# First raw-Bass version of a full pre-LN GNN layer: node projections, edge gather and message, windowed segment sum, update with second LayerNorm

A Trainium2 kernel in raw Bass, reviewed for correctness before it was run.

## The reference

~~~python
import numpy as np
import jax
import jax.numpy as jnp
def _softmax(x, axis=-1):
    return jax.nn.softmax(x, axis=axis)
def _gelu(x):
    return jax.nn.gelu(x, approximate=True)
def _silu(x):
    return jax.nn.silu(x)
def _sigmoid(x):
    return jax.nn.sigmoid(x)
def _layernorm(x, axis=-1, eps=1e-05):
    m = jnp.mean(x, axis=axis, keepdims=True)
    v = jnp.var(x, axis=axis, keepdims=True)
    return (x - m) / jnp.sqrt(v + eps)
def _scatter_add(tgt, idx, src, axis=0):
    return tgt.at[idx].add(src)
def _segment_sum(src, seg, n):
    return jax.ops.segment_sum(src, seg, n)
kernel_name = 'mk_gnn_preln_d1_gnn_r8_f166b4'
def setup_inputs(seed: int=0):
    np.random.seed(seed)
    _w = jnp.asarray
    def _rec_inputs():
        import jax
        import jax.numpy as jnp
        _gk = jax.random.key(seed)
        x = -0.000202 + 1 * jax.random.normal(jax.random.fold_in(_gk, 1), (12500, 64), jnp.float32)
        src = jax.random.randint(jax.random.fold_in(_gk, 2), (400000,), 0, 12500, jnp.int32)
        dst = jnp.minimum((12500 * jax.random.uniform(jax.random.fold_in(_gk, 3), (400000,)) ** 2.0).astype(jnp.int32), 99999)
        _o = jnp.argsort(dst, stable=True)
        src = src[_o]
        dst = dst[_o]
        edge_attr_16 = 0.000283511 + 1.00007 * jax.random.normal(jax.random.fold_in(_gk, 11), (400000, 16), jnp.float32)
        return (x, src, dst, edge_attr_16)
    x, src, dst, edge_attr_16 = _rec_inputs()
    def _L0_gnn_setup():
        import jax, jax.numpy as jnp
        import numpy as np
        N_NODES = 12500
        N_EDGES = 150000
        HIDDEN = 64
        EDGE_DIM = 16
        LN_EPS = 1e-06
        key = jax.random.key(seed)
        ks = jax.random.split(key, 10)
        node_features = jax.random.normal(ks[0], (N_NODES, HIDDEN), dtype=jnp.float32)
        edge_index = jax.random.randint(ks[1], (2, N_EDGES), 0, N_NODES, dtype=jnp.int64)
        edge_features = jax.random.normal(ks[2], (N_EDGES, EDGE_DIM), dtype=jnp.float32)
        s1 = 1.0 / np.sqrt(HIDDEN + EDGE_DIM)
        W1 = jax.random.normal(ks[3], (HIDDEN + EDGE_DIM, HIDDEN), dtype=jnp.float32) * s1
        b1 = jnp.zeros((HIDDEN,), dtype=jnp.float32)
        s2 = 1.0 / np.sqrt(HIDDEN)
        W2 = jax.random.normal(ks[4], (HIDDEN, HIDDEN), dtype=jnp.float32) * s2
        b2 = jnp.zeros((HIDDEN,), dtype=jnp.float32)
        s3 = 1.0 / np.sqrt(2 * HIDDEN)
        W3 = jax.random.normal(ks[5], (2 * HIDDEN, HIDDEN), dtype=jnp.float32) * s3
        b3 = jnp.zeros((HIDDEN,), dtype=jnp.float32)
        ln_scale = jnp.ones((HIDDEN,), dtype=jnp.float32)
        ln_bias = jnp.zeros((HIDDEN,), dtype=jnp.float32)
        return {'node_features': node_features, 'edge_features': edge_features, 'edge_index': edge_index, 'W1': W1, 'b1': b1, 'W2': W2, 'b2': b2, 'W3': W3, 'b3': b3, 'ln_scale': ln_scale, 'ln_bias': ln_bias}
    _L0_gnn_all = _L0_gnn_setup()
    _L0_gnn_in = {k: v for k, v in _L0_gnn_all.items() if k in ('W1', 'b1', 'W2', 'b2', 'W3', 'b3', 'ln_scale', 'ln_bias')}
    del _L0_gnn_all
    return {'x': x, 'src': src, 'dst': dst, 'edge_attr_16': edge_attr_16, 'L0_gnn_W1': _L0_gnn_in['W1'], 'L0_gnn_b1': _L0_gnn_in['b1'], 'L0_gnn_W2': _L0_gnn_in['W2'], 'L0_gnn_b2': _L0_gnn_in['b2'], 'L0_gnn_W3': _L0_gnn_in['W3'], 'L0_gnn_b3': _L0_gnn_in['b3'], 'L0_gnn_ln_scale': _L0_gnn_in['ln_scale'], 'L0_gnn_ln_bias': _L0_gnn_in['ln_bias']}
def reference(x, src, dst, edge_attr_16, L0_gnn_W1, L0_gnn_b1, L0_gnn_W2, L0_gnn_b2, L0_gnn_W3, L0_gnn_b3, L0_gnn_ln_scale, L0_gnn_ln_bias):
    import jax
    import jax.numpy as jnp
    def _L0_gnn_ref(node_features, edge_features, edge_index, W1, b1, W2, b2, W3, b3, ln_scale, ln_bias):
        import jax, jax.numpy as jnp
        import numpy as np
        N_NODES = 12500
        N_EDGES = 150000
        HIDDEN = 64
        EDGE_DIM = 16
        LN_EPS = 1e-06
        src, dst = (edge_index[0], edge_index[1])
        src_feat = node_features[src]
        msg = jnp.concatenate([src_feat, edge_features], axis=-1)
        msg = jax.nn.gelu(msg @ W1 + b1)
        msg = msg @ W2 + b2
        agg = jax.ops.segment_sum(msg, dst, num_segments=node_features.shape[0])
        upd = jnp.concatenate([node_features, agg], axis=-1)
        h = upd @ W3 + b3
        mu = jnp.mean(h, axis=-1, keepdims=True)
        var = jnp.mean(jnp.square(h - mu), axis=-1, keepdims=True)
        h = (h - mu) * jax.lax.rsqrt(var + LN_EPS) * ln_scale + ln_bias
        h = jax.nn.gelu(h)
        return h + node_features
    edge_index = jnp.stack([src, dst])
    h = jnp.maximum(_layernorm(x, axis=-1), 0.0)
    x = x + _L0_gnn_ref(h, edge_attr_16, edge_index, L0_gnn_W1, L0_gnn_b1, L0_gnn_W2, L0_gnn_b2, L0_gnn_W3, L0_gnn_b3, L0_gnn_ln_scale, L0_gnn_ln_bias)
    return x
_drawn_inputs = setup_inputs
def setup_inputs(seed=0):
    import zlib
    import numpy as np
    out = dict(_drawn_inputs(seed))
    spreads = {'L0_gnn_b1': (0.0, 0.1),
     'L0_gnn_b2': (0.0, 0.1),
     'L0_gnn_b3': (0.0, 0.773),
     'L0_gnn_ln_scale': (1.0, 0.2),
     'L0_gnn_ln_bias': (0.0, 0.1)}
    factors = {}
    for name, (base, spread) in spreads.items():
        noise = np.random.default_rng([zlib.crc32(name.encode()), seed]).standard_normal(out[name].shape)
        drawn = base * np.exp(spread * noise) if base else spread * noise
        out[name] = jnp.asarray(drawn.astype(out[name].dtype))
    for name, factor in factors.items():
        out[name] = (out[name] * factor).astype(out[name].dtype)
    return out
~~~

## The kernel

A first version; none has passed the check yet.

The kernel runs the whole layer on five hand-synchronised engines. It normalises the 12500 nodes, projects them once into a DRAM table `h @ W1[0:H]`, gathers table rows per edge, adds the edge term and applies GELU. Messages are summed by sorted destination with one-hot matmuls over 64-wide windows. `W2`, `b2` and the lower half of `W3` are folded into one matrix `w_agg`, and column-centred weights remove the mean step of the second LayerNorm.

~~~python
from contextlib import ExitStack
import concourse.bass as bass
from concourse import mybir
F32 = mybir.dt.float32
I32 = mybir.dt.int32
ALU = mybir.AluOpType
ACT = mybir.ActivationFunctionType
AX = mybir.AxisListType
P = 128
T = 5
SLOTS = 5
W = 64
NP = 125
MAIN_P = 120
PAIRS = 5
UNIT = 4
UNITS = 5
BANK = 512
LN1_EPS = 1e-5
LN2_EPS = 1e-6
def gnn_layer(nc, x, src_t, dst_t, edge_t, w1, b1, w2_t, b2, w3, b3, ln_scale, ln_bias, out):
    N, H = x.shape
    NCH, KE, _ = edge_t.shape
    D = KE // T
    NT = NCH * T
    ROUNDS = NCH // SLOTS
    NJ = N // NP
    BJ = 2 * PAIRS
    NB = NJ // BJ
    FJ = UNIT * UNITS
    FB = NJ // FJ
    Q = max(d for d in range(1, P + 1) if NCH % d == 0)
    QS = NCH // Q
    SHIFT = W.bit_length() - 1
    assert NCH % SLOTS == 0 and NJ % (2 * BJ) == 0 and NJ % FJ == 0 and QS <= 8 and NCH <= 2 * BANK
    table = nc.dram_tensor("table", (N, H), F32, kind="Internal").ap()
    x_v = x.rearrange("(p j) h -> p (j h)", p=NP)
    table_v = table.rearrange("(p j) h -> p (j h)", p=NP)
    out_v = out.rearrange("(p j) h -> p (j h)", p=NP)
    parts = [(0, MAIN_P), (MAIN_P, NP)]
    with ExitStack() as ctx:
        def sb(name, shape, dt=F32):
            return ctx.enter_context(nc.sbuf_tensor(name, shape, dt))
        def sem(name):
            return ctx.enter_context(nc.semaphore(name))
        xr = sb("xr", [NP, NJ * H])
        hq = sb("hq", [NP, NJ * H])
        h_blk = sb("h_blk", [NP, 2, BJ * H])
        hT = sb("hT", [P, 2, PAIRS, NP])
        t_blk = sb("t_blk", [NP, 2, BJ * H])
        sq = sb("sq", [NP, 2, BJ * H])
        mean = sb("mean", [NP, NJ])
        total = sb("total", [NP, NJ])
        var = sb("var", [NP, NJ])
        std = sb("std", [NP, NJ])
        rstd = sb("rstd", [NP, NJ])
        w_edge = sb("w_edge", [KE + 1, T * H])
        w_node = sb("w_node", [P, 4 * H])
        w3a = sb("w3a", [2 * H, H])
        w3b = sb("w3b", [H, H])
        w3c = sb("w3c", [2 * H, H])
        w3bc = sb("w3bc", [H, H])
        w2b = sb("w2b", [H, H + 1])
        w_agg = sb("w_agg", [H + 1, H])
        wsum = sb("wsum", [P, 4])
        b3_row = sb("b3_row", [NP, H])
        b3_c = sb("b3_c", [NP, H])
        scale_row = sb("scale_row", [NP, H])
        bias_row = sb("bias_row", [NP, H])
        eps = sb("eps", [NP, 2])
        ident = sb("ident", [P, P])
        iota = sb("iota", [P, W])
        ones = sb("ones", [1, P])
        src_all = sb("src_all", [P, NT + SLOTS * T], I32)
        dst_all = sb("dst_all", [P, NT], I32)
        rel = dst_all[:].bitcast(F32)
        idx = sb("idx", [P, SLOTS, T], I32)
        edge = sb("edge", [KE + 1, SLOTS, P])
        rows = sb("rows", [P, SLOTS, T * H])
        msg = sb("msg", [P, T, H + 1])
        hot = sb("hot", [P, T, W])
        sums = sb("sums", [H + 1, N + W])
        lo_p = sb("lo_p", [P, NCH])
        hi_p = sb("hi_p", [P, NCH])
        lo_q = sb("lo_q", [Q, QS])
        hi_q = sb("hi_q", [Q, QS])
        span_q = sb("span_q", [Q, QS], I32)
        shift_q = sb("shift_q", [Q, QS], I32)
        count_q = sb("count_q", [Q, QS])
        lo_row = sb("lo_row", [1, NCH])
        count_row = sb("count_row", [1, NCH])
        zero_row = sb("zero_row", [1, NCH])
        base_tab = sb("base_tab", [1, NCH], I32)
        first_tab = sb("first_tab", [1, NCH + 1], I32)
        agg_in = sb("agg_in", [H + 1, UNITS, UNIT, NP])
        psum = ctx.enter_context(nc.psum_tensor("psum", [P, 8 * BANK], F32))
        def bank(b, n=1):
            return psum[:, b * BANK:(b + n) * BANK]
        ps_hT = bank(0, 2).rearrange("p (i n) -> p i n", n=P)
        ps_out = [bank(2, 3).rearrange("p (i n) -> p i n", n=4 * H), bank(5, 3).rearrange("p (i n) -> p i n", n=4 * H)]
        ps_lo = bank(2, 2).rearrange("p (i n) -> p i n", n=P)
        ps_hi = bank(4, 2).rearrange("p (i n) -> p i n", n=P)
        ps_base = bank(6, 2)
        ps_edge = bank(0)
        ps_seg = bank(1)
        ps_wagg = bank(0)
        ps_upd = [bank(2 + u) for u in range(UNITS)]
        x_landed = [sem(f"x_landed{s}") for s in range(2)]
        w_landed, dst_landed, src_landed = sem("w_landed"), sem("dst_landed"), sem("src_landed")
        table_stored = [sem(f"table_stored{s}") for s in range(2)]
        edge_landed = [sem(f"edge_landed{s}") for s in range(SLOTS)]
        rows_landed = [sem(f"rows_landed{s}") for s in range(SLOTS)]
        ranges_landed, out_stored = sem("ranges_landed"), sem("out_stored")
        filled, consts, w_step, w_scaled = sem("filled"), sem("consts"), sem("w_step"), sem("w_scaled")
        summed, averaged, centred, squared = sem("summed"), sem("averaged"), sem("centred"), sem("squared")
        var_ready, std_ready, rstd_ready, h_ready, r_ready = (
            sem("var_ready"), sem("std_ready"), sem("rstd_ready"), sem("h_ready"), sem("r_ready"))
        turned, turned_copied, node_out, t_copied, q_copied = (
            sem("turned"), sem("turned_copied"), sem("node_out"), sem("t_copied"), sem("q_copied"))
        wagg_ready, wagg_copied = sem("wagg_ready"), sem("wagg_copied")
        ends_ready, ends_turned, range_step, base_spread, tables_ready = (
            sem("ends_ready"), sem("ends_turned"), sem("range_step"), sem("base_spread"), sem("tables_ready"))
        idx_ready, u_ready, z_ready, msg_ready = sem("idx_ready"), sem("u_ready"), sem("z_ready"), sem("msg_ready")
        hot_ready, rel_moved, seg_ready, sums_added = (
            sem("hot_ready"), sem("rel_moved"), sem("seg_ready"), sem("sums_added"))
        agg_copied, upd_ready, y_ready, y_squared, var2_ready, std2_ready, rstd2_ready = (
            sem("agg_copied"), sem("upd_ready"), sem("y_ready"), sem("y_squared"), sem("var2_ready"),
            sem("std2_ready"), sem("rstd2_ready"))
        normed, gelu_ready, result_ready = sem("normed"), sem("gelu_ready"), sem("result_ready")
        weights = [(w3a[0:H, :], w3[0:H, :]), (w3a[H:2 * H, :], w3[0:H, :]), (w3b[:], w3[H:2 * H, :]),
                   (w2b[:, 0:H], w2_t), (w2b[:, H:H + 1], b2.rearrange("(k a) -> k a", a=1)),
                   (w_node[0:H, 0:H], w1[0:H, :]), (w_node[H:2 * H, H:2 * H], w1[0:H, :])]
        for t in range(T):
            weights.append((w_edge[t * D:(t + 1) * D, t * H:(t + 1) * H], w1[H:H + D, :]))
            weights.append((w_edge[KE:KE + 1, t * H:(t + 1) * H], b1.rearrange("(a h) -> a h", a=1)))
        for tile, vec in ((b3_row, b3), (scale_row, ln_scale), (bias_row, ln_bias)):
            weights.append((tile[:], vec.rearrange("(a h) -> a h", a=1).broadcast_to([NP, H])))
        W_LANDED = 16 * len(weights)
        def block_cols(b):
            return bass.ds(b * (BJ * H), BJ * H)
        def unit_cols(g):
            return bass.ds(g * (UNIT * H), UNIT * H)
        def final_cols(i):
            return bass.ds(i * (FJ * H), FJ * H)
        def over_h(vec, n):
            return vec.rearrange("p (j a) -> p j a", a=1).broadcast_to([NP, n, H])
        def over_j(row, n):
            return row.rearrange("p (a h) -> p a h", a=1).broadcast_to([NP, n, H])
        def by_node(cols):
            return cols.rearrange("p (j h) -> p j h", h=H)
        block = ctx.enter_context(nc.Block())
        @block.sync
        def _(sp):
            def load_edges(chunk, k):
                sp.dma_start(edge[0:KE, k, :], edge_t[chunk]).then_inc(edge_landed[k], 16)
            for b in range(NB):
                for lo, hi in parts:
                    cols = slice(b * BJ * H, (b + 1) * BJ * H)
                    sp.dma_start(xr[lo:hi, cols], x_v[lo:hi, cols]).then_inc(x_landed[b % 2], 16)
            sp.wait_ge(filled, 1)
            for k in range(SLOTS):
                load_edges(k, k)
            with sp.Fori(0, NB // 2) as i:
                for s in range(2):
                    b = 2 * i + s
                    sp.wait_ge(t_copied, b + 1)
                    for lo, hi in parts:
                        sp.dma_start(table_v[lo:hi, block_cols(b)],
                                     t_blk[lo:hi, s, :]).then_inc(table_stored[s], 16)
            sp.wait_ge(range_step, 5)
            sp.dma_start(lo_row[:].rearrange("a (q s) -> a q s", q=Q), lo_q[:]).then_inc(ranges_landed, 16)
            sp.dma_start(count_row[:].rearrange("a (q s) -> a q s", q=Q), count_q[:]).then_inc(ranges_landed, 16)
            with sp.Fori(0, ROUNDS - 1) as i:
                for k in range(SLOTS):
                    c = i * SLOTS + k
                    sp.wait_ge(u_ready, c + 1)
                    load_edges(c + SLOTS, k)
            with sp.Fori(0, FB) as i:
                sp.wait_ge(result_ready, i + 1)
                for lo, hi in parts:
                    sp.dma_start(out_v[lo:hi, final_cols(i)], xr[lo:hi, final_cols(i)]).then_inc(out_stored, 16)
            sp.wait_ge(out_stored, 16 * 2 * FB)
        @block.gpsimd
        def _(pool):
            nc.gpsimd.memset(edge[:], 1.0).then_inc(filled, 1)
            nc.gpsimd.memset(w_edge[:], 0.0).then_inc(filled, 1)
            nc.gpsimd.memset(w_node[:], 0.0).then_inc(filled, 1)
            nc.gpsimd.memset(eps[:, 0:1], LN1_EPS).then_inc(filled, 1)
            nc.gpsimd.memset(eps[:, 1:2], LN2_EPS).then_inc(filled, 1)
            nc.gpsimd.memset(src_all[:, NT:NT + SLOTS * T], 0).then_inc(filled, 1)
            nc.gpsimd.memset(ident[:], 0.0).then_inc(consts, 1)
            pool.wait_ge(consts, 1)
            nc.gpsimd.affine_select(out=ident[:], in_=ident[:], compare_op=ALU.not_equal, fill=1.0, base=0,
                                    pattern=[[-1, P]], channel_multiplier=1).then_inc(consts, 1)
            nc.gpsimd.iota(iota[:], pattern=[[1, W]], base=0, channel_multiplier=0,
                           allow_small_or_imprecise_dtypes=True).then_inc(consts, 1)
            nc.gpsimd.memset(ones[:], 1.0).then_inc(consts, 1)
            nc.gpsimd.memset(zero_row[:], 0.0).then_inc(consts, 1)
            nc.gpsimd.memset(first_tab[:, 0:1], 0).then_inc(consts, 1)
            nc.gpsimd.memset(msg[:, :, H:H + 1], 1.0).then_inc(consts, 1)
            nc.gpsimd.memset(sums[:], 0.0).then_inc(consts, 1)
            with pool.Fori(0, NB // 2) as i:
                for s in range(2):
                    b = 2 * i + s
                    pool.wait_ge(h_ready, b + 1)
                    nc.gpsimd.tensor_tensor(xr[:, block_cols(b)], xr[:, block_cols(b)], h_blk[:, s, :],
                                            ALU.add).then_inc(r_ready, 1)
            for s in range(2):
                pool.wait_ge(table_stored[s], 16 * 2 * (NB // 2))
            with pool.Fori(0, ROUNDS) as i:
                for k in range(SLOTS):
                    c = i * SLOTS + k
                    pool.wait_ge(idx_ready, c + 1)
                    for t in range(T):
                        nc.gpsimd.indirect_dma_start(
                            out=rows[:, k, t * H:(t + 1) * H], out_offset=None, in_=table,
                            in_offset=bass.IndirectOffsetOnAxis(ap=idx[:, k, t:t + 1], axis=0),
                        ).then_inc(rows_landed[k], 16)
            with pool.Fori(0, FB) as i:
                pool.wait_ge(gelu_ready, i + 1)
                nc.gpsimd.tensor_tensor(xr[:, final_cols(i)], hq[:, final_cols(i)], xr[:, final_cols(i)],
                                        ALU.add).then_inc(result_ready, 1)
        @block.scalar
        def _(act):
            act.dma_start(dst_all[:], dst_t).then_inc(dst_landed, 16)
            act.dma_start(src_all[:, 0:NT], src_t).then_inc(src_landed, 16)
            act.wait_ge(filled, 3)
            for tile, source in weights:
                act.dma_start(tile, source).then_inc(w_landed, 16)
            with act.Fori(0, NB // 2) as i:
                for s in range(2):
                    b = 2 * i + s
                    act.wait_ge(centred, b + 1)
                    nc.scalar.activation(sq[:, s, :], hq[:, block_cols(b)], ACT.Square).then_inc(squared, 1)
            act.wait_ge(var_ready, NB)
            act.wait_ge(filled, 5)
            nc.scalar.activation(std[:], var[:], ACT.Sqrt, bias=eps[:, 0:1], scale=1.0 / H).then_inc(std_ready, 1)
            def node_copies(i, first):
                for s in range(2):
                    b = 2 * i + s
                    act.wait_ge(turned, b + 1)
                    nc.scalar.copy(hT[:, s, :, :], ps_hT[:, 0:PAIRS, 0:NP]).then_inc(turned_copied, 1)
                    act.wait_ge(node_out, b + 1)
                    if not first:
                        act.wait_ge(table_stored[s], 16 * 2 * i)
                    nc.scalar.copy(t_blk[:, s, :].rearrange("p (i n) -> p i n", n=2 * H),
                                   ps_out[s][0:NP, 0:PAIRS, 0:2 * H]).then_inc(t_copied, 1)
            node_copies(0, True)
            with act.Fori(1, NB // 2) as i:
                node_copies(i, False)
            act.wait_ge(wagg_ready, 1)
            nc.scalar.copy(w_agg[:], ps_wagg[0:H + 1, 0:H]).then_inc(wagg_copied, 1)
            act.wait_ge(src_landed, 16)
            act.wait_ge(filled, 6)
            for k in range(SLOTS):
                nc.scalar.copy(idx[:, k, :], src_all[:, k * T:(k + 1) * T]).then_inc(idx_ready, 1)
            act.wait_ge(consts, 7)
            with act.Fori(0, ROUNDS) as i:
                for k in range(SLOTS):
                    c = i * SLOTS + k
                    act.wait_ge(z_ready, c + 1)
                    nc.scalar.activation(msg[:, :, 0:H], rows[:, k, :].rearrange("p (t h) -> p t h", h=H),
                                         ACT.Gelu_apprx_tanh).then_inc(msg_ready, 1)
                    act.wait_ge(msg_ready, c + 1)
                    nc.scalar.copy(idx[:, k, :], src_all[:, bass.ds((c + SLOTS) * T, T)]).then_inc(idx_ready, 1)
            windows = act.value_load(first_tab[0:1, NCH:NCH + 1], min_val=NCH, max_val=1 << 20)
            act.wait_ge(sums_added, windows)
            sums_v = sums[:, 0:N].rearrange("k (p j) -> k j p", p=NP)
            def update_copies(i, first):
                for u in range(UNITS):
                    g = i * UNITS + u
                    if not first:
                        act.wait_ge(upd_ready, g - UNITS + 1)
                    nc.scalar.copy(agg_in[:, u, :, :], sums_v[:, bass.ds(g * UNIT, UNIT), :]).then_inc(agg_copied, 1)
                act.wait_ge(y_ready, (i + 1) * UNITS)
                nc.scalar.activation(sq[:].rearrange("p s n -> p (s n)"), hq[:, final_cols(i)],
                                     ACT.Square).then_inc(y_squared, 1)
            update_copies(0, True)
            with act.Fori(1, FB) as i:
                update_copies(i, False)
            act.wait_ge(var2_ready, FB)
            nc.scalar.activation(std[:], var[:], ACT.Sqrt, bias=eps[:, 1:2], scale=1.0 / H).then_inc(std2_ready, 1)
            with act.Fori(0, FB) as i:
                act.wait_ge(normed, 3 * i + 3)
                nc.scalar.activation(hq[:, final_cols(i)], hq[:, final_cols(i)],
                                     ACT.Gelu_apprx_tanh).then_inc(gelu_ready, 1)
        @block.tensor
        def _(pe):
            pe.wait_ge(w_step, 6)
            nc.tensor.matmul(ps_wagg[0:H + 1, 0:H], w2b[:], w3bc[:], start=True, stop=True).then_inc(wagg_ready, 1)
            pe.wait_ge(wagg_copied, 1)
            pe.wait_ge(consts, 2)
            pe.wait_ge(w_landed, W_LANDED)
            def node_products(i, first):
                for s in range(2):
                    b = 2 * i + s
                    pe.wait_ge(h_ready, b + 1)
                    for q in range(PAIRS):
                        last = nc.tensor.transpose(ps_hT[:, q, 0:NP], h_blk[:, s, q * 2 * H:(q + 1) * 2 * H],
                                                   ident[0:NP, 0:NP])
                    last.then_inc(turned, 1)
                    pe.wait_ge(turned_copied, b + 1)
                    if not first:
                        pe.wait_ge(t_copied, b - 1)
                        pe.wait_ge(q_copied, b - 1)
                    for q in range(PAIRS):
                        last = nc.tensor.matmul(ps_out[s][0:NP, q, :], hT[:, s, q, :], w_node[:],
                                                start=True, stop=True)
                    last.then_inc(node_out, 1)
            node_products(0, True)
            with pe.Fori(1, NB // 2) as i:
                node_products(i, False)
            pe.wait_ge(t_copied, NB)
            pe.wait_ge(q_copied, NB)
            pe.wait_ge(ends_ready, 2)
            for ends, ps in ((lo_p, ps_lo), (hi_p, ps_hi)):
                by_slot = ends[:].rearrange("p (q s) -> p s q", s=QS)
                for s in range(QS):
                    last = nc.tensor.transpose(ps[0:Q, s, :], by_slot[:, s, :], ident[:])
            last.then_inc(ends_turned, 1)
            pe.wait_ge(ranges_landed, 32)
            pe.wait_ge(consts, 4)
            for n in range(0, NCH, BANK):
                m = min(BANK, NCH - n)
                last = nc.tensor.matmul(ps_base[:, n:n + m], ones[:], lo_row[:, n:n + m], start=True, stop=True)
            last.then_inc(base_spread, 1)
            pe.wait_ge(tables_ready, 1)
            with pe.Fori(0, ROUNDS) as i:
                for k in range(SLOTS):
                    c = i * SLOTS + k
                    pe.wait_ge(edge_landed[k], 16 * i + 16)
                    nc.tensor.matmul(ps_edge[:, 0:T * H], edge[:, k, :], w_edge[:],
                                     start=True, stop=True).then_inc(u_ready, 1)
                    first = pe.value_load(first_tab[0:1, bass.ds(c, 1)], min_val=0, max_val=1 << 20)
                    end = pe.value_load(first_tab[0:1, bass.ds(c + 1, 1)], min_val=1, max_val=1 << 20)
                    pe.wait_ge(msg_ready, c + 1)
                    with pe.Fori(first, end) as w:
                        pe.wait_ge(hot_ready, w + 1)
                        for t in range(T):
                            last = nc.tensor.matmul(ps_seg[0:H + 1, 0:W], msg[:, t, :], hot[:, t, :],
                                                    start=(t == 0), stop=(t == T - 1))
                        last.then_inc(seg_ready, 1)
            def updates(i, first):
                for u in range(UNITS):
                    g = i * UNITS + u
                    pe.wait_ge(agg_copied, g + 1)
                    if not first:
                        pe.wait_ge(y_ready, g - UNITS + 1)
                    for j in range(UNIT):
                        last = nc.tensor.matmul(ps_upd[u][0:NP, j * H:(j + 1) * H], agg_in[:, u, j, :], w_agg[:],
                                                start=True, stop=True)
                    last.then_inc(upd_ready, 1)
            updates(0, True)
            with pe.Fori(1, FB) as i:
                updates(i, False)
        @block.vector
        def _(dve):
            def centre(i, s):
                b = 2 * i + s
                js = bass.ds(b * BJ, BJ)
                dve.wait_ge(x_landed[s], 32 * i + 32)
                nc.vector.tensor_reduce(total[:, js], by_node(xr[:, block_cols(b)]), AX.X, ALU.add).then_inc(summed, 1)
                dve.wait_ge(summed, b + 1)
                nc.vector.tensor_scalar(mean[:, js], total[:, js], 1.0 / H, None, ALU.mult).then_inc(averaged, 1)
                dve.wait_ge(averaged, b + 1)
                nc.vector.tensor_tensor(by_node(hq[:, block_cols(b)]), by_node(xr[:, block_cols(b)]),
                                        over_h(mean[:, js], BJ), ALU.subtract).then_inc(centred, 1)
            with dve.Fori(0, NB // 2) as i:
                for s in range(2):
                    centre(i, s)
                for s in range(2):
                    b = 2 * i + s
                    dve.wait_ge(squared, b + 1)
                    nc.vector.tensor_reduce(var[:, bass.ds(b * BJ, BJ)], by_node(sq[:, s, :]), AX.X,
                                            ALU.add).then_inc(var_ready, 1)
            dve.wait_ge(w_landed, W_LANDED)
            nc.vector.tensor_reduce(wsum[:, 0:1], w3a[:], AX.X, ALU.add).then_inc(w_step, 1)
            nc.vector.tensor_reduce(wsum[0:H, 1:2], w3b[:], AX.X, ALU.add).then_inc(w_step, 1)
            nc.vector.tensor_reduce(wsum[0:NP, 2:3], b3_row[:], AX.X, ALU.add).then_inc(w_step, 1)
            dve.wait_ge(w_step, 3)
            for n, rows_n in enumerate((2 * H, H, NP)):
                sum_n = wsum[0:rows_n, n:n + 1]
                nc.vector.tensor_scalar(sum_n, sum_n, 1.0 / H, None, ALU.mult).then_inc(w_scaled, 1)
            dve.wait_ge(w_scaled, 3)
            nc.vector.tensor_scalar(w3bc[:], w3b[:], wsum[0:H, 1:2], None, ALU.subtract).then_inc(w_step, 1)
            nc.vector.tensor_scalar(b3_c[:], b3_row[:], wsum[0:NP, 2:3], None, ALU.subtract).then_inc(w_step, 1)
            for lo in (0, H):
                last = nc.vector.tensor_scalar(w_node[lo:lo + H, 2 * H + lo:3 * H + lo], w3a[lo:lo + H, :],
                                               wsum[lo:lo + H, 0:1], None, ALU.subtract)
            last.then_inc(w_step, 1)
            dve.wait_ge(std_ready, 1)
            nc.vector.reciprocal(rstd[:], std[:]).then_inc(rstd_ready, 1)
            dve.wait_ge(rstd_ready, 1)
            def node_block(i, first):
                for s in range(2):
                    b = 2 * i + s
                    if not first:
                        dve.wait_ge(turned, b - 1)
                        dve.wait_ge(r_ready, b - 1)
                    nc.vector.scalar_tensor_tensor(
                        out=by_node(h_blk[:, s, :]), in0=by_node(hq[:, block_cols(b)]), scalar=0.0,
                        in1=over_h(rstd[:, bass.ds(b * BJ, BJ)], BJ), op0=ALU.max, op1=ALU.mult).then_inc(h_ready, 1)
                for s in range(2):
                    b = 2 * i + s
                    dve.wait_ge(node_out, b + 1)
                    for e in range(2):
                        last = nc.vector.tensor_tensor(
                            hq[:, block_cols(b)].rearrange("p (i e h) -> p i e h", e=2, h=H)[:, :, e, :],
                            ps_out[s][0:NP, 0:PAIRS, (2 + e) * H:(3 + e) * H], over_j(b3_c[:], PAIRS), ALU.add)
                    last.then_inc(q_copied, 1)
            node_block(0, True)
            with dve.Fori(1, NB // 2) as i:
                node_block(i, False)
            dve.wait_ge(dst_landed, 16)
            by_chunk = dst_all[:].rearrange("p (c t) -> p c t", t=T)
            nc.vector.tensor_reduce(lo_p[:], by_chunk, AX.X, ALU.min).then_inc(ends_ready, 1)
            nc.vector.tensor_reduce(hi_p[:], by_chunk, AX.X, ALU.max).then_inc(ends_ready, 1)
            dve.wait_ge(ends_turned, 1)
            nc.vector.tensor_reduce(lo_q[:], ps_lo[0:Q, 0:QS, :], AX.X, ALU.min).then_inc(range_step, 1)
            nc.vector.tensor_reduce(hi_q[:], ps_hi[0:Q, 0:QS, :], AX.X, ALU.max).then_inc(range_step, 1)
            dve.wait_ge(range_step, 2)
            nc.vector.tensor_tensor(span_q[:], hi_q[:], lo_q[:], ALU.subtract).then_inc(range_step, 1)
            dve.wait_ge(range_step, 3)
            nc.vector.tensor_scalar(shift_q[:], span_q[:], SHIFT, None, ALU.arith_shift_right).then_inc(range_step, 1)
            dve.wait_ge(range_step, 4)
            nc.vector.tensor_scalar(count_q[:], shift_q[:], 1.0, None, ALU.add).then_inc(range_step, 1)
            dve.wait_ge(ranges_landed, 32)
            dve.wait_ge(consts, 6)
            nc.vector.tensor_copy(base_tab[:], lo_row[:])
            nc.vector.tensor_tensor_scan(first_tab[:, 1:NCH + 1], count_row[:], zero_row[:], 0.0,
                                         ALU.add, ALU.add).then_inc(tables_ready, 1)
            dve.wait_ge(base_spread, 1)
            nc.vector.tensor_tensor(
                rel.rearrange("p (c t) -> p c t", t=T), by_chunk,
                ps_base[:, 0:NCH].rearrange("p (c a) -> p c a", a=1).broadcast_to([P, NCH, T]),
                ALU.subtract).then_inc(tables_ready, 1)
            dve.wait_ge(tables_ready, 2)
            dve.wait_ge(consts, 8)
            iota_t = iota[:].rearrange("p (a w) -> p a w", a=1).broadcast_to([P, T, W])
            with dve.Fori(0, ROUNDS) as i:
                for k in range(SLOTS):
                    c = i * SLOTS + k
                    base = dve.value_load(base_tab[0:1, bass.ds(c, 1)], min_val=0, max_val=N - 1)
                    first = dve.value_load(first_tab[0:1, bass.ds(c, 1)], min_val=0, max_val=1 << 20)
                    end = dve.value_load(first_tab[0:1, bass.ds(c + 1, 1)], min_val=1, max_val=1 << 20)
                    dve.wait_ge(rows_landed[k], 16 * T * i + 16 * T)
                    dve.wait_ge(u_ready, c + 1)
                    nc.vector.tensor_tensor(rows[:, k, :], rows[:, k, :], ps_edge[:, 0:T * H],
                                            ALU.add).then_inc(z_ready, 1)
                    rel_c = rel[:, bass.ds(c * T, T)]
                    with dve.Fori(first, end) as w:
                        nc.vector.tensor_tensor(
                            hot[:], rel_c.rearrange("p (t a) -> p t a", a=1).broadcast_to([P, T, W]), iota_t,
                            ALU.is_equal).then_inc(hot_ready, 1)
                        nc.vector.tensor_scalar(rel_c, rel_c, -float(W), None, ALU.add).then_inc(rel_moved, 1)
                        dve.wait_ge(seg_ready, w + 1)
                        dve.wait_ge(rel_moved, w + 1)
                        start = nc.s_assert_within(
                            base + (w - first) * W, 0, N - 1,
                            skip_runtime_bounds_check_because="the last window starts at or below the highest dst")
                        window = sums[:, bass.ds(start, W)]
                        nc.vector.tensor_tensor(window, window, ps_seg[0:H + 1, 0:W], ALU.add).then_inc(sums_added, 1)
            def update_block(i):
                for u in range(UNITS):
                    g = i * UNITS + u
                    dve.wait_ge(upd_ready, g + 1)
                    nc.vector.tensor_tensor(hq[:, unit_cols(g)], hq[:, unit_cols(g)], ps_upd[u][0:NP, 0:UNIT * H],
                                            ALU.add).then_inc(y_ready, 1)
                dve.wait_ge(y_squared, i + 1)
                nc.vector.tensor_reduce(var[:, bass.ds(i * FJ, FJ)], by_node(sq[:].rearrange("p s n -> p (s n)")),
                                        AX.X, ALU.add).then_inc(var2_ready, 1)
            with dve.Fori(0, FB) as i:
                update_block(i)
            dve.wait_ge(std2_ready, 1)
            nc.vector.reciprocal(rstd[:], std[:]).then_inc(rstd2_ready, 1)
            dve.wait_ge(rstd2_ready, 1)
            with dve.Fori(0, FB) as i:
                y = by_node(hq[:, final_cols(i)])
                nc.vector.tensor_tensor(y, y, over_h(rstd[:, bass.ds(i * FJ, FJ)], FJ), ALU.mult).then_inc(normed, 1)
                dve.wait_ge(normed, 3 * i + 1)
                nc.vector.tensor_tensor(y, y, over_j(scale_row[:], FJ), ALU.mult).then_inc(normed, 1)
                dve.wait_ge(normed, 3 * i + 2)
                nc.vector.tensor_tensor(y, y, over_j(bias_row[:], FJ), ALU.add).then_inc(normed, 1)
_INS = ["x", "src_t", "dst_t", "edge_t", "w1", "b1", "w2_t", "b2", "w3", "b3", "ln_scale", "ln_bias"]
def kernel(x, src, dst, edge_attr_16, L0_gnn_W1, L0_gnn_b1, L0_gnn_W2, L0_gnn_b2, L0_gnn_W3, L0_gnn_b3,
           L0_gnn_ln_scale, L0_gnn_ln_bias):
    import numpy as np
    import concourse.bacc as bacc
    from concourse.bass_utils import run_bass_kernel_spmd
    x, src, dst, edge_attr = (np.asarray(a) for a in (x, src, dst, edge_attr_16))
    E, D = edge_attr.shape
    chunks = E // (T * P)
    laid = {
        "x": x,
        "src_t": src.reshape(E // P, P).T,
        "dst_t": dst.reshape(E // P, P).T,
        "edge_t": edge_attr.reshape(chunks, T, P, D).transpose(0, 1, 3, 2).reshape(chunks, T * D, P),
        "w1": L0_gnn_W1, "b1": L0_gnn_b1, "w2_t": np.asarray(L0_gnn_W2).T, "b2": L0_gnn_b2,
        "w3": L0_gnn_W3, "b3": L0_gnn_b3, "ln_scale": L0_gnn_ln_scale, "ln_bias": L0_gnn_ln_bias,
    }
    nc = bacc.Bacc("TRN2", target_bir_lowering=False, num_devices=1)
    arrays, args = {}, []
    for name in _INS:
        a = np.ascontiguousarray(laid[name])
        arrays[f"in_{name}"] = a
        args.append(nc.dram_tensor(f"in_{name}", a.shape, mybir.dt.from_np(a.dtype), kind="ExternalInput").ap())
    out = nc.dram_tensor("out", x.shape, F32, kind="ExternalOutput").ap()
    gnn_layer(nc, *args, out)
    result = run_bass_kernel_spmd(nc, [arrays], core_ids=[0])
    return result.results[0]["out"]
~~~

## The check

The check is the build for the chip, then a run in the instruction-level simulator with its race detector on. The run must end, and the outputs must be finite and agree with the reference within bounds. The ways it can end:

A. it passes
B. a data race: two accesses to the same memory (SBUF, PSUM or DRAM) that nothing orders, a PSUM bank conflict among them
C. a semaphore race: a wait that different increments can meet, or an increment or clear that is not ordered with a wait and can change what the wait sees
D. deadlock or hang: instructions wait on each other for ever, whether the build finds the cycle, the simulator stops, or the run times out
E. NaN or inf turns up in an output or on the way
F. wrong values: finite, but they differ from the reference by more than the check allows
G. a read of memory that was never written or still holds another tile's data, or an access out of bounds
H. the build refuses the kernel: no space, an operand or instruction that the hardware rules do not allow, or a check of the builder such as low-precision accumulation
I. the chip stops the program with an error

## The review, before the run

**Sizes.** NCH=625, ROUNDS=125, NJ=100, NB=10, FB=5, Q=125, QS=5; all asserts hold. SBUF comes to about 194 KB per partition, under the roughly 208 KiB usable. There are 62 named semaphores. Every matmul output stays inside one bank.

**Start-up.** `filled` reaches 6 and `consts` reaches 8, and each wait matches its producer. The `edge`, `w_edge` and `w_node` memsets precede the DMAs into them. `w_landed` is awaited only at its full total.

**PE against ACT around `ps_wagg`: least trust.** PE begins with `pe.wait_ge(w_step, 6)`, the `ps_wagg` matmul, then `pe.wait_ge(wagg_copied, 1)`. Only after that does it enter `node_products(0, True)`, the sole source of `turned` and `node_out`.

The only increment of `wagg_copied` is ACT's `nc.scalar.copy(w_agg[:], ...)`. In ACT's program that copy stands after `node_copies(0, True)` and the whole `Fori(1, NB // 2)`. The first instruction of `node_copies` is `act.wait_ge(turned, b + 1)` with b=0, so ACT needs `turned` ≥ 1.

- PE holds `turned` at 0 until `wagg_copied` is 1.
- ACT holds `wagg_copied` at 0 until it has seen `turned` go from 1 to 10.

Neither semaphore has another writer, so this is a closed cycle that does not depend on timing.

The other engines then stop too. DVE finishes w_step=6 and writes both `h_blk` slots, then waits for `node_out` ≥ 1. Pool consumes h_ready 1 and 2 and waits for 3. SP waits for `t_copied` ≥ 1. Nothing can free PE. The wait protects bank 0, which `ps_hT` reuses, so the ACT copy belongs before `node_copies`.

**What could come earlier.**
- `x_landed[s]` is shared by five blocks of two DMAs each, all issued without a wait. DVE waits for `32 * i + 32`. The Trainium skill's page "DMA: Bandwidth & Descriptors" says DMAs in flight on one semaphore can fill each other's count. A strict detector may report this before the stall. `edge_landed`, `rows_landed` and `table_stored` do not have this weakness, because each wait equals everything issued so far.
- Build: the `lo_row` DMA pairs a [1,125,5] view with [125,5]. There are also integer shifts, and loops bounded by register values. These look legal but are not proven.

**What lies behind the stall.**
- ACT reads columns 0:128 and DVE reads columns 128:256 of the same `ps_out[s]` banks. Both are released by `node_out` alone and nothing orders them. The Trainium skill's page "PSUM — Partial Sum Buffer" counts two reads of one bank and quadrant as a collision. The run does not reach this point.
- `ps_edge`: the next write follows `msg_ready`, hence follows DVE's read. Safe.
- `ps_seg` and `hot`: `hot_ready` w+2 follows the `sums` add in DVE order. Safe.
- `msg`: DVE's z for c+1 comes after the last `seg_ready` of c. Safe.
- `rows` and `idx`: refilled only after `msg_ready`. Safe.
- `sums` has N+W columns, so the last window fits. The `src_all` tail covers the prefetch up to column 3150.
- `sq`: the next Square waits on `centred` or `y_ready`, which follow the previous reduce in DVE order. Safe.

**Numerics.** max(x−mean,0)·rstd equals relu of the LayerNorm because rstd is positive. The centred `w3`, `b3` and `w_agg` give y−mu directly. The count row carries `b2`. The tanh GELU matches jax's default. A chunk spans about 40 destinations at most, so mostly one window. No value fault found.

Chances: A 1%, B 5%, C 15%, D 70%, E 1%, F 1%, G 1%, H 5%, I 1%.

Forecast: D.

## The result

The version failed with a semaphore race.

~~~text
SemaphoreRace: DVE (I-1778) waits for semaphore $100 x_landed0 >= 32, which can be met by SP (I-52) (incremented it to 16), SP (I-53) (incremented it to 32) and also by SP (I-60) (incremented it to 80), SP (I-61) (incremented it to 96): on hardware the wait may pass after either.
~~~

## The repair

A later version passed the same check. Against the failing version:

~~~diff
--- before.py
+++ after.py
@@ -153,10 +153,15 @@
         def _(sp):
             def load_edges(chunk, k):
                 sp.dma_start(edge[0:KE, k, :], edge_t[chunk]).then_inc(edge_landed[k], 16)
-            for b in range(NB):
+            def load_x(b, s):
                 for lo, hi in parts:
-                    cols = slice(b * BJ * H, (b + 1) * BJ * H)
-                    sp.dma_start(xr[lo:hi, cols], x_v[lo:hi, cols]).then_inc(x_landed[b % 2], 16)
+                    sp.dma_start(xr[lo:hi, block_cols(b)], x_v[lo:hi, block_cols(b)]).then_inc(x_landed[s], 16)
+            for s in range(2):
+                load_x(s, s)
+            with sp.Fori(0, NB // 2 - 1) as i:
+                for s in range(2):
+                    sp.wait_ge(centred, 2 * i + s + 1)
+                    load_x(2 * i + s + 2, s)
             sp.wait_ge(filled, 1)
             for k in range(SLOTS):
                 load_edges(k, k)
@@ -211,11 +216,13 @@
                 for k in range(SLOTS):
                     c = i * SLOTS + k
                     pool.wait_ge(idx_ready, c + 1)
+                    pool.nop(nofuse=True)
                     for t in range(T):
                         nc.gpsimd.indirect_dma_start(
                             out=rows[:, k, t * H:(t + 1) * H], out_offset=None, in_=table,
                             in_offset=bass.IndirectOffsetOnAxis(ap=idx[:, k, t:t + 1], axis=0),
                         ).then_inc(rows_landed[k], 16)
+            pool.wait_ge(r_ready, NB)
             with pool.Fori(0, FB) as i:
                 pool.wait_ge(gelu_ready, i + 1)
                 nc.gpsimd.tensor_tensor(xr[:, final_cols(i)], hq[:, final_cols(i)], xr[:, final_cols(i)],
@@ -235,6 +242,8 @@
             act.wait_ge(var_ready, NB)
             act.wait_ge(filled, 5)
             nc.scalar.activation(std[:], var[:], ACT.Sqrt, bias=eps[:, 0:1], scale=1.0 / H).then_inc(std_ready, 1)
+            act.wait_ge(wagg_ready, 1)
+            nc.scalar.copy(w_agg[:], ps_wagg[0:H + 1, 0:H]).then_inc(wagg_copied, 1)
             def node_copies(i, first):
                 for s in range(2):
                     b = 2 * i + s
@@ -248,8 +257,6 @@
             node_copies(0, True)
             with act.Fori(1, NB // 2) as i:
                 node_copies(i, False)
-            act.wait_ge(wagg_ready, 1)
-            nc.scalar.copy(w_agg[:], ps_wagg[0:H + 1, 0:H]).then_inc(wagg_copied, 1)
             act.wait_ge(src_landed, 16)
             act.wait_ge(filled, 6)
             for k in range(SLOTS):
@@ -333,8 +340,8 @@
                                      start=True, stop=True).then_inc(u_ready, 1)
                     first = pe.value_load(first_tab[0:1, bass.ds(c, 1)], min_val=0, max_val=1 << 20)
                     end = pe.value_load(first_tab[0:1, bass.ds(c + 1, 1)], min_val=1, max_val=1 << 20)
-                    pe.wait_ge(msg_ready, c + 1)
                     with pe.Fori(first, end) as w:
+                        pe.wait_ge(msg_ready, c + 1)
                         pe.wait_ge(hot_ready, w + 1)
                         for t in range(T):
                             last = nc.tensor.matmul(ps_seg[0:H + 1, 0:W], msg[:, t, :], hot[:, t, :],
@@ -402,7 +409,7 @@
                         in1=over_h(rstd[:, bass.ds(b * BJ, BJ)], BJ), op0=ALU.max, op1=ALU.mult).then_inc(h_ready, 1)
                 for s in range(2):
                     b = 2 * i + s
-                    dve.wait_ge(node_out, b + 1)
+                    dve.wait_ge(t_copied, b + 1)
                     for e in range(2):
                         last = nc.vector.tensor_tensor(
                             hq[:, block_cols(b)].rearrange("p (i e h) -> p i e h", e=2, h=H)[:, :, e, :],
@@ -452,14 +459,14 @@
                         nc.vector.tensor_tensor(
                             hot[:], rel_c.rearrange("p (t a) -> p t a", a=1).broadcast_to([P, T, W]), iota_t,
                             ALU.is_equal).then_inc(hot_ready, 1)
+                        dve.wait_ge(seg_ready, w + 1)
                         nc.vector.tensor_scalar(rel_c, rel_c, -float(W), None, ALU.add).then_inc(rel_moved, 1)
-                        dve.wait_ge(seg_ready, w + 1)
-                        dve.wait_ge(rel_moved, w + 1)
                         start = nc.s_assert_within(
                             base + (w - first) * W, 0, N - 1,
                             skip_runtime_bounds_check_because="the last window starts at or below the highest dst")
                         window = sums[:, bass.ds(start, W)]
                         nc.vector.tensor_tensor(window, window, ps_seg[0:H + 1, 0:W], ALU.add).then_inc(sums_added, 1)
+                        dve.wait_ge(rel_moved, w + 1)
             def update_block(i):
                 for u in range(UNITS):
                     g = i * UNITS + u
~~~

## Which parts matter

Each of these was run through the same check:

- only the part of the repair at lines 156 to 159 (from `for b in range(NB):`) of the failing version: deadlocked ("DeadlockException: Deadlock detected! / simulate(): machine quiescent with 13 timeline(s) still parked — deadlock: /   core 0 I-1178: parked on SemWait { wait: SyncWait { sync_type: semaphore, id: 134, ant_name: Some("node_out"), wait_mode: sem_ge_imm, wait_value: Some(1), wait_reg: None }, receive_overhead_ns: 7 }")
- the repair without its part at lines 214 to 219 (from `for t in range(T):`) of the failing version: failed with a data race ("RaceCondition: Single-core race (core 0) / READ(xr) without proper synchronization with prior op WRITE(xr) which is Pool instruction #28, but this READ is only synchronized with Pool instructions through #27. / Prior Instruction I-256 :  PL TensorTensor out=[dt.float32@xr_set:R[Pool_tmp_261][[6400, 125], [1, 640]]] in=[dt.float32@xr_set:R[Pool_tmp_261][[6400, 125], [1, 640]], dt.float32@h_blk_set:[[1280, 125], [1, 640]]] op=AluOpType.add  update:S[r_ready]++1")
- the repair without its part at lines 238 to 238 (from `def node_copies(i, first):`) of the failing version: deadlocked ("DeadlockException: Deadlock detected! / simulate(): machine quiescent with 13 timeline(s) still parked — deadlock: /   core 0 I-1182: parked on SemWait { wait: SyncWait { sync_type: semaphore, id: 135, ant_name: Some("t_copied"), wait_mode: sem_ge_imm, wait_value: Some(1), wait_reg: None }, receive_overhead_ns: 7 }")
- the repair without its part at lines 251 to 338 (from `act.wait_ge(wagg_ready, 1)`) of the failing version: failed with a data race ("PsumBankConflict: PSUM bank conflict (core 0): PE WRITE(psum) and the earlier Activation READ(psum) both use PSUM bank 0, partitions 0-31, and nothing orders them: the earlier instruction is Activation instruction #55 and engine PE is only synchronized with Activation instructions through #54. Two engines may not access one 2048-byte PSUM bank within the same 32-partition quadrant at the same time, reads included and whether or not their bytes overlap (here partitions 0-64 on Activation and 0-127 on PE): the bank is one single-ported RAM per partition an")
- the repair without its part at lines 405 to 405 (from `dve.wait_ge(node_out, b + 1)`) of the failing version: failed with a data race ("PsumBankConflict: PSUM bank conflict (core 0): Activation READ(psum) and the earlier DVE READ(psum) both use PSUM bank 2, partitions 0-31, and nothing orders them: the earlier instruction is DVE instruction #55 and engine Activation is only synchronized with DVE instructions through #52. Two engines may not access one 2048-byte PSUM bank within the same 32-partition quadrant at the same time, reads included and whether or not their bytes overlap (here partitions 0-124 on DVE and 0-124 on Activation): the bank is one single-ported RAM per partition and th")
- the repair without its part at lines 455 to 463 (from `nc.vector.tensor_scalar(rel_c, rel_c, -float(W), None, ALU.add).then_i`) of the failing version: failed with a data race ("RaceCondition: Single-core race (core 0) / WRITE(dst_all) without proper synchronization with prior op READ(dst_all) which is DVE instruction #93, but this WRITE is only synchronized with DVE instructions through #91. / Prior Instruction I-1330 : DVE TensorTensor out=[dt.float32@hot_set:[[320, 128], [1, 320]]] in=[dt.float32@dst_all_set:R[DVE_tmp_1335][[3125, 128], [1, 5], [0, 64]], dt.float32@iota_set:[[64, 128], [0, 5], [1, 64]]] op=AluOpType.is_equal  update:S[hot_ready]++1")

## Why

**The fault.** SP issues all x loads in a plain Python loop with no wait in it: `for b in range(NB):` with `sp.dma_start(xr[lo:hi, cols], x_v[lo:hi, cols]).then_inc(x_landed[b % 2], 16)`. NB is 10 and each block is split in two by `parts`, so 20 DMAs go out. Ten of them increment `x_landed0`, for blocks 0, 2, 4, 6 and 8.

DVE waits in `centre` with `dve.wait_ge(x_landed[s], 32 * i + 32)`. On its first trip with s=0 it needs 32. That value is meant to say that both halves of block 0 have landed.

**How the message comes about.** With two instructions per block in issue order, I-52 and I-53 are block 0 (to 16 and 32). I-60 and I-61 come eight instructions later and are block 4: the third pair on `x_landed0`, to 80 and 96. All are in flight together, and nothing makes all of block 0's increments land before any of block 4's. A count of 32 can therefore be made of other blocks' completions, which is what the message says. Why the tool names block 4 and not block 2 is not shown.

This wait is DVE's first in program order. It comes ahead of everything that could raise `w_step`.

**What removes it.** The part at lines 156 to 159 does. `load_x` issues blocks 0 and 1. SP then waits `centred` ≥ 2i+s+1 before it issues block 2i+s+2 on the same semaphore. DVE increments `centred` for block b only after passing its wait for block b. So when DVE waits for 32i+32 on `x_landed[s]`, at most i+1 pairs have been issued there, and the wait equals everything issued. This is a cure, not a silencing: only the awaited increments can meet the wait. Run alone, this part ended the semaphore race and the run went on to a deadlock.

**The faults behind it**, which the other parts remove and which have nothing to do with the first message:

- **Deadlock.** In PE's code `pe.wait_ge(wagg_copied, 1)` stands before `node_products`, the only source of `turned`. In ACT's code `node_copies`, whose first wait is `turned` ≥ 1, stands before the `w_agg` copy, the only source of `wagg_copied`. Each waits for the other. The repair moves the copy before `node_copies`. Without the early copy (line 238) there is no copy left at all, and the run deadlocks on `t_copied`. With both copies (in a run that also left the `msg_ready` wait unmoved), PE and ACT conflict on bank 0; the ACT read over partitions 0-64 is the `w_agg` copy.
- **`xr`.** Without the part holding `pool.wait_ge(r_ready, NB)`, a read of `xr` races with Pool's own earlier add. DVE's last wait on `r_ready` asks for 8 of 10, so it does not cover the last two adds.
- **`ps_out`.** ACT and DVE read the same banks with nothing ordering them, which is a bank conflict in bank 2. Making DVE wait on `t_copied` orders them.
- **`rel_c`.** The in-place `tensor_scalar` overwrites `dst_all` while the `is_equal` before it may still be reading. Moving `dve.wait_ge(seg_ready, w + 1)` ahead of it orders them.

**Not settled.** `pool.nop(nofuse=True)` and the move of `pe.wait_ge(msg_ready, c + 1)` were only tested together with other lines, so no run shows what either does alone.

## On a chip

Yes, it could do harm. By the Trainium skill's page "DMA: Bandwidth & Descriptors", an HWDGE copy over 120 partitions uses 15 engines and one over 5 partitions uses 5, so the sequencer adds 1 + 11 = 12 at once per block. Three blocks queued on `x_landed0` already give 36, so the wait for 32 could pass before block 0 has landed and DVE would reduce stale bytes; no chip run is shown.

## The review in hindsight

The review named this cause but chose another letter. It wrote that `x_landed[s]` is "shared by five blocks of two DMAs each, all issued without a wait", gave the rule, and added: "A strict detector may report this before the stall." It then left C at 15% and forecast D.

The step that went wrong was the ranking. The check runs with its race detector on, and the x wait is the first thing DVE does. The deadlock needs `w_step` = 6, which DVE reaches only after its whole `centre` loop, and a stall is reported only once the machine is quiescent. Placing the two faults in program order would have put C first.

The deadlock itself was traced correctly, and the run with only the x-load part shows it as the next failure. The ACT/DVE conflict on `ps_out` was also right.

Two later faults were missed. The review never followed `rel_c`, which is read and then rewritten in place with no wait between. It also did not check Pool's final add on `xr` against Pool's own earlier add.

## What to carry to other kernels

For every DMA semaphore, compare the value awaited with the sum of all increments that may have been issued on it by the time of the wait. If more may have been issued than is awaited, and nothing holds the later ones back until the awaited ones have landed, later transfers can meet the wait; one cure is to pace the issues by a consumer semaphore so that the two are equal. When several faults are found, order them by which instruction executes first: here the race at an engine's first wait was reported before a deadlock that forms later. Check same-engine read-then-overwrite and write-then-read pairs as well, because each needed a semaphore wait between its two instructions here.
